# Pacing of the GpSimd row scatter with a small memset after each indirect DMA, and a compacted constant table that frees the SBUF for it

A Trainium2 kernel in raw Bass, reviewed for correctness before it was run.

## The reference

~~~python
import numpy as np
import jax
import jax.numpy as jnp
def _softmax(x, axis=-1):
    return jax.nn.softmax(x, axis=axis)
def _gelu(x):
    return jax.nn.gelu(x, approximate=True)
def _silu(x):
    return jax.nn.silu(x)
def _sigmoid(x):
    return jax.nn.sigmoid(x)
def _layernorm(x, axis=-1, eps=1e-05):
    m = jnp.mean(x, axis=axis, keepdims=True)
    v = jnp.var(x, axis=axis, keepdims=True)
    return (x - m) / jnp.sqrt(v + eps)
def _scatter_add(tgt, idx, src, axis=0):
    return tgt.at[idx].add(src)
def _segment_sum(src, seg, n):
    return jax.ops.segment_sum(src, seg, n)
kernel_name = 'mk_macaron_d1_jaxref_r8_b676f5'
def setup_inputs(seed: int=0):
    np.random.seed(seed)
    _w = jnp.asarray
    def _L0_attn_setup():
        import jax, jax.numpy as jnp
        import numpy as np
        import math
        B, S, D, H, DH = (4, 256, 128, 8, 64)
        SCALE = 1.0 / math.sqrt(DH)
        EPS = 1e-08
        def _xavier(key, shape, gain):
            std = gain * np.sqrt(2.0 / (shape[0] + shape[1]))
            return (jax.random.normal(key, shape, jnp.float32) * std).astype(jnp.float32)
        def _stable_lse(a, b):
            m = jnp.maximum(a, b)
            return m + jnp.log1p(jnp.exp(-jnp.abs(a - b)))
        key = jax.random.key(seed)
        ks = jax.random.split(key, 7)
        return {'x': jax.random.normal(ks[0], (B, S, D), jnp.float32), 'W_q': _xavier(ks[1], (H * DH, D), 0.1), 'W_k': _xavier(ks[2], (H * DH, D), 0.1), 'W_v': _xavier(ks[3], (D, D), 1.0), 'W_alpha_w': jax.random.normal(ks[4], (H * DH, D), jnp.float32) * 0.01, 'W_alpha_b': jnp.ones((H * DH,), jnp.float32), 'W_o': _xavier(ks[5], (D, D), 0.1)}
    _L0_attn_in = _L0_attn_setup()
    def _L0_ffn_setup():
        import jax, jax.numpy as jnp
        import numpy as np
        LATENT = 128
        LEAF_W = 64
        DEPTH = 4
        N_LEAVES = 2 ** DEPTH
        N_NODES = 2 ** DEPTH - 1
        B, S = (4, 256)
        def _fff_params(key, prefix):
            ks = jax.random.split(key, 4)
            d, h, l, n = (LATENT, LEAF_W, N_LEAVES, N_NODES)
            s_in = 1.0 / np.sqrt(d).astype(np.float32)
            s_h = 1.0 / np.sqrt(h).astype(np.float32)
            return {f'{prefix}_node_w': jax.random.normal(ks[0], (n, d), jnp.float32) * s_in, f'{prefix}_node_b': jax.random.normal(ks[1], (n,), jnp.float32) * s_in, f'{prefix}_w1': jax.random.normal(ks[2], (l, d, h), jnp.float32) * s_in, f'{prefix}_b1': jnp.zeros((l, h), jnp.float32), f'{prefix}_w2': jax.random.normal(ks[3], (l, h, d), jnp.float32) * s_h, f'{prefix}_b2': jnp.zeros((l, d), jnp.float32)}
        def _fff(x, node_w, node_b, w1, b1, w2, b2):
            Bx, Sx, D = x.shape
            xf = x.reshape(-1, D)
            N = xf.shape[0]
            cur = jnp.zeros((N,), jnp.int32)
            for _ in range(DEPTH):
                pw = node_w[cur]
                score = jnp.einsum('nd,nd->n', xf, pw) + node_b[cur]
                cur = 2 * cur + 1 + (score >= 0).astype(jnp.int32)
            leaf = cur - N_NODES
            sel = jax.nn.one_hot(leaf, N_LEAVES, dtype=xf.dtype)
            hidden_all = jax.nn.relu(jnp.einsum('nd,ldh->lnh', xf, w1) + b1[:, None, :])
            hidden = hidden_all * sel.T[:, :, None]
            out = jnp.einsum('lnh,lho->no', hidden, w2) + sel @ b2
            return out.reshape(Bx, Sx, D)
        key = jax.random.key(seed)
        kx, kq, kk, kv = jax.random.split(key, 4)
        inp = {'x': jax.random.normal(kx, (B, S, LATENT), jnp.float32)}
        inp.update(_fff_params(kq, 'q'))
        inp.update(_fff_params(kk, 'k'))
        inp.update(_fff_params(kv, 'v'))
        return inp
    _L0_ffn_in = _L0_ffn_setup()
    _d = {'L0_attn_x': _L0_attn_in['x'], 'L0_attn_W_q': _L0_attn_in['W_q'], 'L0_attn_W_k': _L0_attn_in['W_k'], 'L0_attn_W_v': _L0_attn_in['W_v'], 'L0_attn_W_alpha_w': _L0_attn_in['W_alpha_w'], 'L0_attn_W_alpha_b': _L0_attn_in['W_alpha_b'], 'L0_attn_W_o': _L0_attn_in['W_o'], 'L0_ffn_q_node_w': _L0_ffn_in['q_node_w'], 'L0_ffn_q_node_b': _L0_ffn_in['q_node_b'], 'L0_ffn_q_w1': _L0_ffn_in['q_w1'], 'L0_ffn_q_b1': _L0_ffn_in['q_b1'], 'L0_ffn_q_w2': _L0_ffn_in['q_w2'], 'L0_ffn_q_b2': _L0_ffn_in['q_b2'], 'L0_ffn_k_node_w': _L0_ffn_in['k_node_w'], 'L0_ffn_k_node_b': _L0_ffn_in['k_node_b'], 'L0_ffn_k_w1': _L0_ffn_in['k_w1'], 'L0_ffn_k_b1': _L0_ffn_in['k_b1'], 'L0_ffn_k_w2': _L0_ffn_in['k_w2'], 'L0_ffn_k_b2': _L0_ffn_in['k_b2'], 'L0_ffn_v_node_w': _L0_ffn_in['v_node_w'], 'L0_ffn_v_node_b': _L0_ffn_in['v_node_b'], 'L0_ffn_v_w1': _L0_ffn_in['v_w1'], 'L0_ffn_v_b1': _L0_ffn_in['v_b1'], 'L0_ffn_v_w2': _L0_ffn_in['v_w2'], 'L0_ffn_v_b2': _L0_ffn_in['v_b2']}
    _x0 = _d['L0_attn_x']
    _d['L0_attn_x'] = jax.random.normal(jax.random.fold_in(jax.random.key(seed), 1), (8, 1024, 128), dtype=_x0.dtype)
    del _x0
    return _d
def reference(L0_attn_x, L0_attn_W_q, L0_attn_W_k, L0_attn_W_v, L0_attn_W_alpha_w, L0_attn_W_alpha_b, L0_attn_W_o, L0_ffn_q_node_w, L0_ffn_q_node_b, L0_ffn_q_w1, L0_ffn_q_b1, L0_ffn_q_w2, L0_ffn_q_b2, L0_ffn_k_node_w, L0_ffn_k_node_b, L0_ffn_k_w1, L0_ffn_k_b1, L0_ffn_k_w2, L0_ffn_k_b2, L0_ffn_v_node_w, L0_ffn_v_node_b, L0_ffn_v_w1, L0_ffn_v_b1, L0_ffn_v_w2, L0_ffn_v_b2):
    def _L0_attn_ref(x, W_q, W_k, W_v, W_alpha_w, W_alpha_b, W_o):
        import jax, jax.numpy as jnp
        import numpy as np
        import math
        B, S, D, H, DH = (4, 256, 128, 8, 64)
        SCALE = 1.0 / math.sqrt(DH)
        EPS = 1e-08
        def _xavier(key, shape, gain):
            std = gain * np.sqrt(2.0 / (shape[0] + shape[1]))
            return (jax.random.normal(key, shape, jnp.float32) * std).astype(jnp.float32)
        def _stable_lse(a, b):
            m = jnp.maximum(a, b)
            return m + jnp.log1p(jnp.exp(-jnp.abs(a - b)))
        Bx, Sx, _ = x.shape
        q = (x @ W_q.T).reshape(Bx, Sx, H, DH)
        k = (x @ W_k.T).reshape(Bx, Sx, H, DH)
        v = x @ W_v.T
        b = (q * k).sum(-1) * SCALE
        alpha = (x @ W_alpha_w.T + W_alpha_b).reshape(Bx, Sx, H, DH)
        a = -jax.nn.softplus(alpha).sum(-1)
        vs = jnp.sign(v)
        vs = jnp.where(vs == 0, jnp.ones_like(vs), vs)
        vl = jnp.log(jnp.abs(v) + EPS)
        ln0 = b[:, 0]
        nm0 = b[:, 0, :, None] + vl[:, 0, None, :]
        sg0 = jnp.broadcast_to(vs[:, 0, None, :], nm0.shape)
        y0 = (sg0 * jnp.exp(nm0 - ln0[..., None])).sum(-2)
        def step(carry, inp):
            ln, nm, sg = carry
            a_t, b_t, vl_t, vs_t = inp
            ln = _stable_lse(a_t + ln, b_t)
            dec = a_t[..., None] + nm
            new = b_t[..., None] + vl_t[:, None, :]
            m = jnp.maximum(dec, new)
            ssum = sg * jnp.exp(dec - m) + vs_t[:, None, :] * jnp.exp(new - m)
            nsg = jnp.sign(ssum)
            nsg = jnp.where(nsg == 0, jnp.ones_like(nsg), nsg)
            nm = m + jnp.log(jnp.abs(ssum) + EPS)
            y = (nsg * jnp.exp(nm - ln[..., None])).sum(-2)
            return ((ln, nm, nsg), y)
        xs = (jnp.moveaxis(a[:, 1:], 1, 0), jnp.moveaxis(b[:, 1:], 1, 0), jnp.moveaxis(vl[:, 1:], 1, 0), jnp.moveaxis(vs[:, 1:], 1, 0))
        _, ys = jax.lax.scan(step, (ln0, nm0, sg0), xs)
        y = jnp.concatenate([y0[:, None, :], jnp.moveaxis(ys, 0, 1)], axis=1)
        return y @ W_o.T
    def _L0_ffn_ref(x, q_node_w, q_node_b, q_w1, q_b1, q_w2, q_b2, k_node_w, k_node_b, k_w1, k_b1, k_w2, k_b2, v_node_w, v_node_b, v_w1, v_b1, v_w2, v_b2):
        import jax, jax.numpy as jnp
        import numpy as np
        LATENT = 128
        LEAF_W = 64
        DEPTH = 4
        N_LEAVES = 2 ** DEPTH
        N_NODES = 2 ** DEPTH - 1
        B, S = (4, 256)
        def _fff_params(key, prefix):
            ks = jax.random.split(key, 4)
            d, h, l, n = (LATENT, LEAF_W, N_LEAVES, N_NODES)
            s_in = 1.0 / np.sqrt(d).astype(np.float32)
            s_h = 1.0 / np.sqrt(h).astype(np.float32)
            return {f'{prefix}_node_w': jax.random.normal(ks[0], (n, d), jnp.float32) * s_in, f'{prefix}_node_b': jax.random.normal(ks[1], (n,), jnp.float32) * s_in, f'{prefix}_w1': jax.random.normal(ks[2], (l, d, h), jnp.float32) * s_in, f'{prefix}_b1': jnp.zeros((l, h), jnp.float32), f'{prefix}_w2': jax.random.normal(ks[3], (l, h, d), jnp.float32) * s_h, f'{prefix}_b2': jnp.zeros((l, d), jnp.float32)}
        def _fff(x, node_w, node_b, w1, b1, w2, b2):
            Bx, Sx, D = x.shape
            xf = x.reshape(-1, D)
            N = xf.shape[0]
            cur = jnp.zeros((N,), jnp.int32)
            for _ in range(DEPTH):
                pw = node_w[cur]
                score = jnp.einsum('nd,nd->n', xf, pw) + node_b[cur]
                cur = 2 * cur + 1 + (score >= 0).astype(jnp.int32)
            leaf = cur - N_NODES
            sel = jax.nn.one_hot(leaf, N_LEAVES, dtype=xf.dtype)
            hidden_all = jax.nn.relu(jnp.einsum('nd,ldh->lnh', xf, w1) + b1[:, None, :])
            hidden = hidden_all * sel.T[:, :, None]
            out = jnp.einsum('lnh,lho->no', hidden, w2) + sel @ b2
            return out.reshape(Bx, Sx, D)
        q = _fff(x, q_node_w, q_node_b, q_w1, q_b1, q_w2, q_b2)
        k = _fff(x, k_node_w, k_node_b, k_w1, k_b1, k_w2, k_b2)
        v = _fff(x, v_node_w, v_node_b, v_w1, v_b1, v_w2, v_b2)
        scale = 1.0 / np.sqrt(LATENT).astype(np.float32)
        attn = jax.nn.softmax(jnp.einsum('bqd,bkd->bqk', q, k) * scale, axis=-1)
        return jnp.einsum('bqk,bkd->bqd', attn, v)
    x = L0_attn_x
    x = x + 0.5 * _L0_ffn_ref(_layernorm(x, axis=-1), L0_ffn_q_node_w, L0_ffn_q_node_b, L0_ffn_q_w1, L0_ffn_q_b1, L0_ffn_q_w2, L0_ffn_q_b2, L0_ffn_k_node_w, L0_ffn_k_node_b, L0_ffn_k_w1, L0_ffn_k_b1, L0_ffn_k_w2, L0_ffn_k_b2, L0_ffn_v_node_w, L0_ffn_v_node_b, L0_ffn_v_w1, L0_ffn_v_b1, L0_ffn_v_w2, L0_ffn_v_b2)
    x = x + _L0_attn_ref(_layernorm(x, axis=-1), L0_attn_W_q, L0_attn_W_k, L0_attn_W_v, L0_attn_W_alpha_w, L0_attn_W_alpha_b, L0_attn_W_o)
    x = x + 0.5 * _L0_ffn_ref(_layernorm(x, axis=-1), L0_ffn_q_node_w, L0_ffn_q_node_b, L0_ffn_q_w1, L0_ffn_q_b1, L0_ffn_q_w2, L0_ffn_q_b2, L0_ffn_k_node_w, L0_ffn_k_node_b, L0_ffn_k_w1, L0_ffn_k_b1, L0_ffn_k_w2, L0_ffn_k_b2, L0_ffn_v_node_w, L0_ffn_v_node_b, L0_ffn_v_w1, L0_ffn_v_b1, L0_ffn_v_w2, L0_ffn_v_b2)
    return x
_drawn_inputs = setup_inputs
def setup_inputs(seed=0):
    import zlib
    import numpy as np
    out = dict(_drawn_inputs(seed))
    spreads = {'L0_attn_W_alpha_b': (1.0, 0.6),
     'L0_ffn_q_b1': (0.0, 0.8),
     'L0_ffn_q_b2': (0.0, 0.8),
     'L0_ffn_k_b1': (0.0, 0.8),
     'L0_ffn_k_b2': (0.0, 0.8),
     'L0_ffn_v_b1': (0.0, 0.705),
     'L0_ffn_v_b2': (0.0, 0.388)}
    factors = {'L0_attn_W_q': 173.2,
     'L0_attn_W_k': 64.0,
     'L0_ffn_q_node_w': 7.2,
     'L0_ffn_q_node_b': 8.0,
     'L0_ffn_q_w1': 8.0,
     'L0_ffn_q_w2': 6.968,
     'L0_ffn_k_node_w': 7.017,
     'L0_ffn_k_node_b': 8.0,
     'L0_ffn_k_w1': 8.0,
     'L0_ffn_k_w2': 7.061,
     'L0_ffn_v_node_b': 3.609,
     'L0_attn_W_alpha_w': 8.0}
    for name, (base, spread) in spreads.items():
        noise = np.random.default_rng([zlib.crc32(name.encode()), seed]).standard_normal(out[name].shape)
        drawn = base * np.exp(spread * noise) if base else spread * noise
        out[name] = jnp.asarray(drawn.astype(out[name].dtype))
    for name, factor in factors.items():
        out[name] = (out[name] * factor).astype(out[name].dtype)
    return out
~~~

## The kernel before

This version passed the check below.

Parts that the change does not touch are left out, as marked.

~~~python
from contextlib import ExitStack
import concourse.bass as bass
from concourse import mybir
P = 128
D = 128
S = 1024
NB = 8
GB = 4
NG = NB // GB
TB = S // P
NT = GB * TB
NF = 3
NL = 16
FL = NF * NL
HID = 64
NN = NL - 1
N45 = NF * NN
SLOTS = -(-(NT + NL - 1) // 4) * 4
QUADS = SLOTS // 4
NQ = NF * QUADS
WCOL = 196
H = 8
DH = 64
HD = H * DH
GH = GB * H
RING = 3
LN_EPS = 1e-5
EPS = 1e-8
ATT_SCALE = 1.0 / float(D) ** 0.5
MIX_SCALE = 1.0 / float(DH) ** 0.5
FAR = -1.0e30
ALU = mybir.AluOpType
ACT = mybir.ActivationFunctionType
F32 = mybir.dt.float32
F32R = mybir.dt.float32r
BF16 = mybir.dt.bfloat16
I32 = mybir.dt.int32
AX_X = mybir.AxisListType.X
FORDER = (1, 0, 2)
C = 32
CQ = P // C
C_ID = 0
C_THR = C_ID + P
C_RST16 = C_THR + NT
C_SLOT = C_RST16 + FL
C_F16 = C_SLOT + 1
C_TS = C_F16 + NF
C_BLK = C_TS + C
C_ROWS = C_BLK + CQ
C_OWN = C_ROWS + CQ
C_ONE = C_OWN + GH * CQ
C_KEPT = C_ONE + 1
C_NEGL = C_KEPT
C_SEL = C_NEGL + P
C_END = C_SEL + H * P
COST = {
    "PE": dict(rturn=0.45, node=0.9, tot=0.22, leaft=0.1, place=0.8, xt=0.45, h=0.9, y=0.9, keys=0.45, query=0.12,
               score=0.66, tp=0.44, pv=0.88, mt=0.45, mv=0.66, z=0.88, mq=0.66, mk=0.66, ma=0.9, tok=0.45, ut=0.9,
               wb=0.9, ends=2.0, pb=0.9, st=0.45, yb=2.4),
    "ACT": dict(rsq=0.5, rturn=0.6, xt=0.6, relu=1.1, yo=0.6, keys=0.6, query=0.28, expo=1.3, pt=0.6, msq=0.5, mth=0.6,
                sq=0.6, abs=0.6, exp=0.63, ln=0.63, zc=0.6, enter=0.4, wch=0.45, ends=0.4, turned=2.6, before=0.6,
                ra=1.1, rb=1.1),
    "DVE": dict(rstat=3.2, rroot=0.7, norm=2.2, rbias=0.55, tree=1.0, cum=1.2, base=0.9, slots=0.6, table=0.2,
                place=1.7, mixw=5.0, keys=0.63, query=0.24, peak=1.35, pt=0.63, xt=0.63, yo=0.63, rturn=0.63, inv=0.15, o=0.3, mstat=3.2, mroot=0.7,
                xn=1.1, mtl=0.63, vsign=1.3, qk=1.3, dec=1.3, tokc=0.65, rmax=2.4, rsum=2.4, first=0.5, wcl=1.1,
                scan=1.6, sum=2.2, zero=0.2, states=0.7, mout=0.65),
    "POOL": dict(scat=2.5, fetch=1.0, val=1.0, len=1.9, pend=2.0, prods=2.0, blocks=1.1),
    "SP": dict(w=2.6, x=0.5, y=0.5, mixw=3.0, dout=0.5, din=7.6, out=0.5),
}
EITHER = ("ACT", "DVE")
SEEN = {"PE": 0.25, "ACT": 0.1, "DVE": 0.1, "POOL": 0.1, "SP": 2.3}
RSUM = 4
RMAX = 3
TURN = 0.22
SPELL = 3.4
LOW, HIGH, GAP = 0.2, 0.7, 0.6
RANK = {"route": (0, 1, 0, 1), "scatter": (0, 1, 2, 3), "leaves": (0, 1, 2, 1), "attention": (0, 1, 2, 2), "project": (0, 1), "recur": (0, 1)}
class Use:
    def __init__(self, bank, number, prior):
        self.bank, self.number, self.prior = bank, number, prior
class Banks:
    def __init__(self):
        self.number = [0] * 8
        self.latest = [[] for _ in range(8)]
        self.free = [0.0] * 8
        self.uses, self.of, self.since = {}, {}, {}
        self.attention = False
    def take(self, key, now):
        if key[0] == "s":
            choice = [(2 * p, 2 * p + 1) for p in range(2)]
        else:
            choice = [(b,) for b in ((4, 5, 6, 7) if self.attention else (4, 5, 6, 7, 0, 1, 2, 3))]
        choice = [c for c in choice if all(self.free[b] is not None and self.free[b] <= now for b in c)]
        if not choice:
            return False
        banks = min(choice, key=lambda c: max(self.free[b] for b in c))
        self.since[key] = max(self.free[b] for b in banks)
# ... lines 98 to 397 left out
class Waits:
    def __init__(self, e):
        self.e, self.seen = e, {}
    def wait_ge(self, sem, value):
        if value > self.seen.get(sem.name, 0):
            self.seen[sem.name] = value
            self.e.wait_ge(sem, value)
class Own:
    def __init__(self, sem):
        self.sem, self.n = sem, 0
# ... lines 408 to 410 left out
def build_kernel(nc, io):
    ctx = ExitStack()
    def sb(name, shape, dt):
        return ctx.enter_context(nc.sbuf_tensor(name, shape, dt))
    def sem(name):
        return ctx.enter_context(nc.semaphore(name))
    order, uses, turns = plan()
    pairs = [ctx.enter_context(nc.psum_tensor(f"pair{i}", [P, 2, 512], F32)) for i in range(2)]
    singles = [ctx.enter_context(nc.psum_tensor(f"one{i}", [P, 512], F32)) for i in range(4)]
    bank_ap = [pairs[0][:, 0, :], pairs[0][:, 1, :], pairs[1][:, 0, :], pairs[1][:, 1, :]] + [t[:] for t in singles]
    s_full = [sem(f"s_full{b}") for b in range(8)]
    s_empty = [sem(f"s_empty{b}") for b in range(8)]
    def ps(u):
        return bank_ap[u.bank]
    def pair_ps(u):
        return pairs[u.bank // 2]
    def empty(*key):
        u = uses[key]
        return s_empty[u.bank], u.number
    def full(*key):
        u = uses[key]
        return s_full[u.bank], u.number
    xs = {(g, f): nc.dram_tensor(f"xs{g}{f}", [SLOTS * P, D], F32, kind="Internal").ap() for g in range(NG) for f in range(NF)}
    ys = {(g, f): nc.dram_tensor(f"ys{g}{f}", [SLOTS * P, D], F32, kind="Internal").ap() for g in range(NG) for f in range(NF)}
    cst = sb("cst", [P, C_KEPT], F32)
    ident = cst[:, C_ID:C_ID + P]
    negl = sb("negl", [P, P], BF16)
    ones = sb("ones", [P, P], BF16)
    tsmask = cst[:, C_TS:C_TS + C]
    blk = cst[:, C_BLK:C_BLK + CQ]
    rows = cst[:, C_ROWS:C_ROWS + CQ]
    own_rows = cst[:, C_OWN:C_OWN + GH * CQ].rearrange("p (k c) -> p k c", c=CQ)
    sel = sb("sel", [P, H, P], F32R)
    nodew = sb("nodew", [P, N45], F32)
    nodeb = sb("nodeb", [P, N45], F32)
    wq_h = sb("wq_h", [P, 3 * HD], F32R)
    wq_l = sb("wq_l", [P, 3 * HD], F32R)
    wv_h = sb("wv_h", [P, D], F32R)
    wv_l = sb("wv_l", [P, D], F32R)
    wo = sb("wo", [P, D], F32)
    ab = sb("ab", [P, HD], F32R)
    one_r = sb("one_r", [P, 1], F32R)
    X = sb("X", [P, NB * TB, D], F32)
    XH = [sb(f"XH{g}", [P, NT, D], F32) for g in range(NG)]
    bits = sb("bits", [P, NT, N45], BF16)
    spot = sb("spot", [P, NL * NT], F32)
    restart = sb("restart", [P, NL * NT], BF16)
    oh_room = sb("oh", [P, FL * NT // 2], F32)
    cum_room = sb("cum", [P, FL * NT // 2], F32)
    oh = oh_room[:].bitcast(BF16)
    cum = cum_room[:].bitcast(BF16)
    stats = sb("stats", [P, TB, 6], F32)
    mv = sb("mv", [P, NT, 2], F32)
    rstd = sb("rstd", [P, 3 * NT], F32)
    sm = sb("sm", [P, 4, FL], F32)
    smi = sb("smi", [P, 2, NL], I32)
    first_slot = sb("first_slot", [P, FL], BF16)
    pos = [sb(f"pos{g}", [P, NF, NT], I32) for g in range(NG)]
    leaf = [sb(f"leaf{g}", [1, NF, SLOTS], I32) for g in range(NG)]
    xq = [sb(f"xq{i}", [P, 4, D], F32) for i in range(RING)]
    wl = [sb(f"wl{i}", [P, 4, WCOL], F32) for i in range(RING)]
    xt = [sb(f"xt{i}", [P, 4, P], F32) for i in range(2)]
    hid = [sb(f"hid{i}", [HID + 1, 4, P], F32) for i in range(2)]
    yo = [sb(f"yo{i}", [P, 4, D], F32) for i in range(2)]
    rxt = [t[:, 0:4 * P].rearrange("p (a b) -> p a b", b=P) for t in (oh_room, cum_room)]
    raw = [sb(f"raw{i}", [P, D], F32) for i in range(5)]
    v = [sb(f"v{i}", [P, TB, D], F32) for i in range(2)]
    kh = [sb(f"kh{i}", [P, S], F32R) for i in range(2)]
    kl = [sb(f"kl{i}", [P, S], F32R) for i in range(2)]
    qh = [sb(f"qh{i}", [P, P], F32R) for i in range(2)]
    ql = [sb(f"ql{i}", [P, P], F32R) for i in range(2)]
    pr = [sb(f"pr{i}", [P, S], F32) for i in range(2)]
    pt = [sb(f"pt{i}", [P, 4, P], F32) for i in range(3)]
    st = [sb(f"st{i}", [P, 4], F32) for i in range(4)]
    mt_h = sb("mt_h", [P, 512], F32R)
    mt_l = sb("mt_l", [P, 512], F32R)
    m_mv = sb("m_mv", [P, NT, 2], F32)
    m_rs = sb("m_rs", [P, 3 * NT], F32)
    xm = sb("xm", [P, 512], F32)
    sp = [sb(f"sp{i}", [P, HD], F32) for i in range(3)]
    tok = [sb("tok_a", [P, TB, GH], F32), sb("tok_b", [P, TB, GH], F32)]
    wc = sb("wc", [P, TB, C], F32)
    wc_h = sb("wc_h", [P, TB * C], F32R)
    wc_l = sb("wc_l", [P, TB * C], F32R)
    run = sb("run", [P, TB, C], F32)
    enter = sb("enter", [P, TB, GH], F32)
    last = wc[:].rearrange("p i (h c) -> p i h c", c=CQ)
    HW = TB * C
    room = [sb("room_a", [P, 4 * HW], F32), sb("room_b", [P, 5 * HW], F32), sb("room_c", [P, 4 * HW], F32), sb("room_d", [P, 4 * HW], F32)]
    sa, sbb, smx = room[0][0:GH, 0:S], room[1][0:GH, 0:S], room[2][0:GH, 0:S]
    zeros, staged, bias_row = room[0][:], room[1][:, 0:C_END - C_KEPT], room[3][0:1, 0:128]
    span = [room[0][:], room[1][:, HW:5 * HW]]
    half_sum = room[1][:, 0:HW]
    ends = room[2]
    first = room[2][:, 0:HW].rearrange("p (i t) -> p i t", t=C)
    gsum = room[3]
    prods_end = room[0][:].rearrange("p (k i c) -> p k i c", k=GH, i=TB)
    states = room[1][:, 0:S + 1]
    turned = room[2][:].rearrange("p (i b c h) -> p i b c h", i=TB, b=GB, c=CQ)
    before = room[1][:, 0:S].rearrange("p (i d) -> p i d", d=D)
    prods = room[0][:].rearrange("p (i c t) -> p i c t", i=TB, c=CQ)
    diagonal = [room[2][:, k * 512:(k + 1) * 512].rearrange("p (i c t) -> p i c t", i=4, c=CQ) for k in range(2)]
    wd = [nc.dram_tensor(f"wd{m}", [GH, S], F32, kind="Internal").ap() for m in range(NG)]
    s_x = [sem(f"s_x{b}") for b in range(NB)]
    s_const = sem("s_const")
    s_mixw = sem("s_mixw")
    s_zeroed = {(g, f): sem(f"s_zeroed{g}{f}") for g in range(NG) for f in range(NF)}
    s_scat = {(g, f): sem(f"s_scat{g}{f}") for g in range(NG) for f in range(NF)}
    s_xq = [sem(f"s_xq{i}") for i in range(RING)]
    s_wl = [[sem(f"s_wl{i}_{q}") for q in range(4)] for i in range(RING)]
    s_yst = [sem(f"s_yst{i}") for i in range(2)]
    s_raw = [sem(f"s_raw{i}") for i in range(5)]
    s_val = [sem(f"s_val{i}") for i in range(2)]
    s_out = sem("s_out")
    s_wout = sem("s_wout")
    s_win = sem("s_win")
    s_var = sem("s_var")
    s_mvar = sem("s_mvar")
    s_norm = sem("s_norm")
    s_cum = sem("s_cum")
    s_base = sem("s_base")
    s_slot = sem("s_slot")
    s_pos = sem("s_pos")
    s_negmax = sem("s_negmax")
    s_xm = sem("s_xm")
    s_tok = [sem("s_tok_a"), sem("s_tok_b")]
    s_ra = sem("s_ra")
    s_rb = sem("s_rb")
    s_decay = sem("s_decay")
    s_uin = sem("s_uin")
    s_wcz = sem("s_wcz")
    s_zero = sem("s_zero")
    s_wch = sem("s_wch")
    s_wcl = sem("s_wcl")
    s_run = sem("s_run")
    s_last = sem("s_last")
    s_half = sem("s_half")
    s_const_ok = sem("s_const_ok")
    s_memset = sem("s_memset")
    s_mixw_ok = sem("s_mixw_ok")
    s_vec = sem("s_vec")
    s_rstd = sem("s_rstd")
    s_mrstd = sem("s_mrstd")
    s_kh = sem("s_kh")
    s_qh = sem("s_qh")
    s_mth = sem("s_mth")
    s_soft = sem("s_soft")
    s_turned = sem("s_turned")
    s_ea = sem("s_ea")
    s_eb = sem("s_eb")
    s_act = sem("s_act")
    s_pv = sem("s_pv")
    s_len = sem("s_len")
    s_pend = sem("s_pend")
    s_prods = sem("s_prods")
    s_block = sem("s_block")
    n_q = GB * TB
    gathers = fetch_order()
    n_raw = len(gathers)
    fetched = {what: r for r, what in enumerate(gathers)}
    def raw_no(j, f, i):
        return j * n_raw + fetched[f, i]
    def raw_turn(j, r):
        f, i = gathers[r]
        return ("q", j, i) if f == 0 else ("k", j, i // TB, (i % TB) // 4)
    def sync(e):
        w = Waits(e)
        ids = {}
        def load_x(j, k):
            g, (fi, u) = j % 2, divmod(k, QUADS)
            f, kk = FORDER[fi], j * NQ + k
            if k >= RING:
                w.wait_ge(*full("xt", j, k - RING))
            elif j:
                w.wait_ge(*full("xt", j - 1, NQ - RING + k))
            w.wait_ge(s_scat[g, f], 16 * NT * (j // 2 + 1))
            c0 = u * 4 * P
            e.dma_start(xq[kk % RING][:], xs[g, f][c0:c0 + 4 * P].rearrange("(t p) d -> p t d", p=P)).then_inc(s_xq[kk % RING], 16)
        def load_w(j, k):
            g, (fi, u) = j % 2, divmod(k, QUADS)
            f, kk = FORDER[fi], j * NQ + k
            if u % 2 == 0:
                w.wait_ge(*empty("leaf", j, f))
                _, ids[k] = nc.values_load_multi_w_load_instructions(
                    leaf[g][0:1, f, u * 4:u * 4 + 8], engines=[mybir.EngineType.SP], min_val=0, max_val=FL - 1,
                    skip_runtime_bounds_check_because="the table is clamped to its 48 rows where it is made")
            row, q0 = (ids[k - 1], 4) if u % 2 else (ids[k], 0)
            if k >= RING:
                w.wait_ge(*full("y", j, k - RING))
            elif j:
                w.wait_ge(*full("y", j - 1, NQ - RING + k))
            for q in range(4):
                e.dma_start(wl[kk % RING][:, q, :], io["wp"][bass.ds(row[q0 + q], 1)].rearrange("o p c -> p (o c)")).then_inc(s_wl[kk % RING][q], 16)
        def store_y(j, k):
            g, (fi, u) = j % 2, divmod(k, QUADS)
            kk, c0 = j * NQ + k, u * 4 * P
            w.wait_ge(*empty("y", j, k))
            e.dma_start(ys[g, FORDER[fi]][c0:c0 + 4 * P].rearrange("(t p) d -> p t d", p=P), yo[kk % 2][:]).then_inc(s_yst[kk % 2], 16)
        xv = io["x"].rearrange("b (t p) d -> p (b t) d", p=P)
        out = io["out"].rearrange("b (t p) d -> p (b t) d", p=P)
        e.dma_start(cst[:], io["cst"][:, 0:C_KEPT]).then_inc(s_const, 16)
        e.dma_start(staged, io["cst"][:, C_KEPT:C_END]).then_inc(s_const, 16)
        for g in range(NG):
            for b in range(g * GB, (g + 1) * GB):
                e.dma_start(X[:, b * TB:(b + 1) * TB, :], xv[:, b * TB:(b + 1) * TB, :]).then_inc(s_x[b], 16)
                if b == 0:
                    e.dma_start(nodew[:], io["nodew"]).then_inc(s_const, 16)
                    e.dma_start(nodeb[:], io["nodeb"].partition_broadcast(P)).then_inc(s_const, 16)
            w.wait_ge(s_memset, 1)
            for f in FORDER:
                zv = xs[g, f].rearrange("(n p r) d -> n p (r d)", p=P, r=8)
                for n in range(SLOTS // 8):
                    e.dma_start(zv[n], zeros).then_inc(s_zeroed[g, f], 16)
        for step, *a in order["SP"]:
            if step == "w":
                load_w(*a)
            elif step == "x":
                load_x(*a)
            elif step == "y":
                store_y(*a)
            elif step == "mixw":
                v0 = v[0][:].rearrange("p t d -> p (t d)")
                v1 = v[1][:].rearrange("p t d -> p (t d)")
                e.dma_start(wo[:], io["wo"]).then_inc(s_mixw, 16)
                e.dma_start(v1[:, 512:640], io["wv"]).then_inc(s_mixw, 16)
                e.dma_start(v1[0:1, 640:1024], io["alpha_b"][:, 0:384]).then_inc(s_mixw, 16)
                e.dma_start(bias_row, io["alpha_b"][:, 384:512]).then_inc(s_mixw, 16)
                e.dma_start(v0, io["wqka"][:, 0:1024]).then_inc(s_mixw, 16)
                e.dma_start(v1[:, 0:512], io["wqka"][:, 1024:1536]).then_inc(s_mixw, 16)
            elif step == "dout":
                m = a[0]
                w.wait_ge(s_decay, m + 1)
                e.dma_start(wd[m], sa).then_inc(s_wout, 16)
            elif step == "din":
                m = a[0]
                w.wait_ge(s_wout, 16 * (m + 1))
                if m:
                    w.wait_ge(*full("e", m - 1, GB - 1))
                for b in range(GB):
                    for c in range(CQ):
                        p0 = b * 32 + c * H
                        e.dma_start(wc[p0:p0 + H], wd[m][b * H:(b + 1) * H].rearrange("h (i c t) -> c h i t", i=TB, c=CQ)[c]).then_inc(s_win, 16)
            elif step == "out":
                j, b = a
                g = j % 2
                c = slice((g * GB + b) * TB, (g * GB + b + 1) * TB)
                w.wait_ge(*empty("o", j, b * TB + TB - 1))
                e.dma_start(out[:, c, :], X[:, c, :]).then_inc(s_out, 16)
        w.wait_ge(s_out, 16 * NB)
    def gpsimd(e):
        w = Waits(e)
        def fetch(j, rr):
            f, i = gathers[rr]
            g, r = j % 2, raw_no(j, f, i)
            fi = FORDER.index(f)
            if r >= 5:
                w.wait_ge(*full(*raw_turn((r - 5) // n_raw, (r - 5) % n_raw)))
            kk = j * NQ + (fi + 1) * QUADS - 1
            w.wait_ge(s_yst[kk % 2], 16 * (kk // 2 + 1))
            w.wait_ge(s_yst[(kk - 1) % 2], 16 * ((kk - 1) // 2 + 1))
            e.indirect_dma_start(
                raw[r % 5][:], None, ys[g, f],
                bass.IndirectOffsetOnAxis(ap=pos[g][:, f, i:i + 1], axis=0)).then_inc(s_raw[r % 5], 16)
        def fetch_v(j, b, i):
            g, bb = j % 2, j * GB + b
            kk = j * NQ + NQ - 1
            w.wait_ge(s_yst[kk % 2], 16 * (kk // 2 + 1))
            w.wait_ge(s_yst[(kk - 1) % 2], 16 * ((kk - 1) // 2 + 1))
            w.wait_ge(s_mixw_ok, 1)
            if bb >= 2:
                w.wait_ge(*full("o", (bb - 2) // GB, (bb - 2) % GB * TB + TB - 1))
            e.indirect_dma_start(
                v[bb % 2][:, i, :], None, ys[g, 2],
                bass.IndirectOffsetOnAxis(ap=pos[g][:, 2, b * TB + i:b * TB + i + 1], axis=0)).then_inc(s_val[bb % 2], 16)
        def lengths(m, n):
            b, hh = divmod(n, 2)
            if n == 0:
                w.wait_ge(s_wout, 16 * (m + 1))
                w.wait_ge(*empty("ut", m))
            elif n == 1:
                w.wait_ge(*full("ut", m))
            else:
                w.wait_ge(s_half, 2 * GB * m + n - 1)
                w.wait_ge(s_last, 2 * GB * m + n - 1)
            h0 = b * H + hh * 4
            e.tensor_tensor(span[hh].rearrange("p (h i t) -> p h i t", h=4, i=TB),
                            tsmask.unsqueeze(1).unsqueeze(1).to_broadcast([P, 4, TB, C]),
                            enter[:, :, h0:h0 + 4].rearrange("p i h -> p h i").unsqueeze(3).to_broadcast([P, 4, TB, C]),
                            ALU.mult).then_inc(s_len, 1)
        def blocks(m, n):
            if n >= 2:
                w.wait_ge(*full("yb", m, n - 2))
            g4 = gsum[:, n * 4 * C:(n + 1) * 4 * C].rearrange("p (i t) -> p i t", t=C)
            e.tensor_tensor(diagonal[n % 2], g4.unsqueeze(2).to_broadcast([P, 4, CQ, C]),
                            blk.unsqueeze(1).unsqueeze(3).to_broadcast([P, 4, CQ, C]), ALU.mult).then_inc(s_block, 1)
        for step, *a in order["POOL"]:
            if step == "scat":
                j, fi, i0 = a
                g, f = j % 2, FORDER[fi]
                w.wait_ge(s_pos, 3 * j + fi + 1)
                w.wait_ge(s_zeroed[g, f], 16 * (SLOTS // 8))
                for i in range(i0, i0 + 2):
                    e.indirect_dma_start(
                        xs[g, f], bass.IndirectOffsetOnAxis(ap=pos[g][:, f, i:i + 1], axis=0),
                        XH[g][:, i, :], None).then_inc(s_scat[g, f], 16)
            elif step == "fetch":
                fetch(*a)
            elif step == "val":
                fetch_v(*a)
            elif step == "len":
                lengths(*a)
            elif step == "pend":
                m = a[0]
                w.wait_ge(s_half, 2 * GB * (m + 1))
                w.wait_ge(s_last, 2 * GB * (m + 1))
                w.wait_ge(s_run, m + 1)
                e.tensor_tensor(prods_end, own_rows.unsqueeze(2).to_broadcast([P, GH, TB, CQ]),
                                run[:, :, C - 1].unsqueeze(1).unsqueeze(3).to_broadcast([P, GH, TB, CQ]), ALU.mult).then_inc(s_pend, 1)
            elif step == "prods":
                m = a[0]
                w.wait_ge(*full("pb", m, 0))
                w.wait_ge(*full("pb", m, 1))
                e.tensor_tensor(prods, run[:].unsqueeze(2).to_broadcast([P, TB, CQ, C]),
                                rows.unsqueeze(1).unsqueeze(3).to_broadcast([P, TB, CQ, C]), ALU.mult).then_inc(s_prods, 1)
            elif step == "blocks":
                m, n = a
                w.wait_ge(*full("st", m, 0))
                w.wait_ge(*full("st", m, 1))
                blocks(m, n)
    def scalar(e):
        e.preload_act_table_set("natural_log_exp_and_others")
        w = Waits(e)
        own = Own(s_act)
        def flat(t):
            return t[:].rearrange("p a b -> p (a b)")
        def turn_r(j, hb, q):
            u = uses["rx", j, hb, q]
            w.wait_ge(*full("rx", j, hb, q))
            if j and hb == 0:
                w.wait_ge(s_pos, 3 * j)
            e.copy(rxt[q].rearrange("p a b -> p (a b)"), ps(u)).then_inc(s_empty[u.bank], 1)
        def turn_x(j, k):
            kk = j * NQ + k
            w.wait_ge(*full("xt", j, k))
            if k >= 2:
                w.wait_ge(*full("h", j, k - 2))
            elif j:
                w.wait_ge(*full("h", j - 1, NQ - 2 + k))
            e.copy(flat(xt[kk % 2]), ps(uses["xt", j, k])).then_inc(s_empty[uses["xt", j, k].bank], 1)
        def query(j, n):
            nn = j * n_q + n
            w.wait_ge(*full("q", j, n))
            if nn >= 2:
                w.wait_ge(*full("s", (nn - 2) // n_q, (nn - 2) % n_q))
            e.copy(qh[nn % 2][:], ps(uses["q", j, n])[:, 0:P]).then_inc(s_qh, 1)
        def keys(j, b, half):
# ... lines 767 to 910 left out
    def vector(e):
        w = Waits(e)
        own = Own(s_vec)
        def flat(t):
            return t[:].rearrange("p a b -> p (a b)")
# ... lines 916 to 983 left out
        e.memset(zeros, 0.0).then_inc(s_memset, 1)
        e.memset(ones[:], 1.0)
        e.memset(restart[:], 1.0).then_inc(*own.next())
        e.memset(ab[:].bitcast(F32), 0.0).then_inc(*own.next())
# ... lines 988 to 999 left out
        setup = own.n
        cnt, ci, posf = sm[:, 0, :], sm[:, 1, :], sm[:, 2, NL:NL + NT]
        c16, l3 = sm[0:SLOTS, 2, 0:NL], sm[0:SLOTS, 3, 0:NF]
        def tree(f, s):
            mine = bits[:, :, f * NN:(f + 1) * NN]
            path = cum[:, f * NL * NT:f * NL * NT + NT * 14].rearrange("p (i n) -> p i n", n=14)
            if s == 0:
                e.tensor_copy(path[:, :, 1], mine[:, :, 0]).then_inc(*own.next())
# ... lines 1008 to 1015 left out
            if s == 1:
                out = oh[:, f * NL * NT:(f + 1) * NL * NT].rearrange("p (l two i) -> p l two i", two=2, i=NT)
                prev = path[:, :, 6:14].rearrange("p i l -> p l i")
                w.wait_ge(own.sem, own.n)
# ... lines 1020 to 1023 left out
        for step, *a in order["DVE"]:
# ... lines 1025 to 1053 left out
            elif step == "cum":
                j, f = a
                sl = slice(f * NL * NT, (f + 1) * NL * NT)
                follow("tree")
                e.tensor_tensor_scan(cum[:, sl], restart[:], oh[:, sl], 0.0, ALU.mult, ALU.add).then_inc(s_cum, 1)
            elif step == "base":
                j, f = a
                u = uses["tot", j, f]
                sl = slice(f * NL, (f + 1) * NL)
                rows_i, slots_i = smi[:, 0, :], smi[:, 1, :]
                w.wait_ge(*full("tot", j, f))
                e.tensor_scalar(rows_i, ps(u)[:, 0:NL], float(P - 1), None, ALU.add).then_inc(s_empty[u.bank], 1)
                w.wait_ge(*empty("tot", j, f))
                e.tensor_scalar(slots_i, rows_i, 7, None, ALU.logical_shift_right).then_inc(*own.next())
                w.wait_ge(own.sem, own.n)
                e.tensor_copy(cnt[:, sl], slots_i).then_inc(*own.next())
                w.wait_ge(own.sem, own.n)
                e.tensor_tensor_scan(ci[:, sl], cst[:, C_RST16:C_RST16 + NL], cnt[:, sl], 0.0, ALU.mult, ALU.add).then_inc(*own.next())
                marks["base", f] = own.n
                w.wait_ge(own.sem, own.n)
                e.tensor_tensor(first_slot[:, sl], ci[:, sl], cnt[:, sl], ALU.subtract).then_inc(s_base, 1)
            elif step == "slots":
                j, f = a
                follow(("base", f))
                e.tensor_scalar(c16, ci[0:SLOTS, f * NL:(f + 1) * NL], cst[0:SLOTS, C_SLOT:C_SLOT + 1], None, ALU.is_le).then_inc(*own.next())
                w.wait_ge(own.sem, own.n)
                e.reduce_sum(l3[:, f:f + 1], c16, AX_X).then_inc(*own.next())
                w.wait_ge(own.sem, own.n)
                e.tensor_scalar(l3[:, f:f + 1], l3[:, f:f + 1], float(NL - 1), float(f * NL), ALU.min, ALU.add).then_inc(s_slot, 1)
            elif step == "table":
                j, f = a
# ... lines 1085 to 1087 left out
            elif step == "place":
# ... lines 1089 to 1092 left out
                e.tensor_tensor(z, ps(u).rearrange("p (l i) -> p l i", i=NT),
                                oh[:, f * NL * NT:(f + 1) * NL * NT].rearrange("p (l i) -> p l i", i=NT), ALU.mult).then_inc(s_empty[u.bank], 1)
                w.wait_ge(*empty("place", j, f))
                e.reduce_sum(posf, z.rearrange("p l i -> p i l"), AX_X).then_inc(*own.next())
# ... lines 1097 to 1315 left out
    def tensor(e):
        w = Waits(e)
        def begin(*key):
            for p in uses[key].prior:
                w.wait_ge(s_empty[p.bank], p.number)
            for _ in range(turns.get(key, 0)):
                e.matmul(ps(uses[key]), ones[:], restart[:], start=True, stop=True)
            return ps(uses[key])
        def done(i, *key):
# ... lines 1325 to 1393 left out
        for step, *a in order["PE"]:
# ... lines 1395 to 1404 left out
            elif step == "tot":
# ... lines 1406 to 1409 left out
                w.wait_ge(s_cum, 3 * j + FORDER.index(f) + 1)
                rows_to = cum[:, f * NL * NT:(f + 1) * NL * NT].rearrange("p (l i) -> p l i", i=NT)
                done(e.matmul(tot[:, 0:NL], ones[:], rows_to[:, :, NT - 1], start=True, stop=True), "tot", j, f)
            elif step == "leaft":
                j, f = a
# ... lines 1415 to 1417 left out
            elif step == "place":
                j, f = a
                sl = slice(f * NL * NT, (f + 1) * NL * NT)
                bank = begin("place", j, f)
                w.wait_ge(s_cum, 3 * j + FORDER.index(f) + 1)
                e.matmul(bank, negl[:], oh[:, sl], start=True, stop=False)
                e.matmul(bank, ones[:], cum[:, sl], start=False, stop=False)
                w.wait_ge(s_base, 3 * j + FORDER.index(f) + 1)
                done(e.matmul(bank, ones[:], first_slot[:, f * NL:(f + 1) * NL].unsqueeze(2).to_broadcast([P, NL, NT]),
                              start=False, stop=True), "place", j, f)
            elif step == "xt":
# ... lines 1429 to 1518 left out
            elif step == "ends":
                m, b = a
                bank = begin("e", m, b)
                w.wait_ge(s_last, 2 * GB * m + 2 * b + 2)
                w.wait_ge(*empty("z", m, 2 * b + 1))
                out = bank[:, 0:HW].rearrange("p (h i c) -> p i h c", h=H, i=TB)
                for i in range(TB):
                    t = e.matmul(out[:, i], XH[m][:, b * TB + i, :], last[:, i], start=True, stop=True)
                done(t, "e", m, b)
            elif step == "pb":
                m, q = a
                bank = begin("pb", m, q)
                w.wait_ge(s_pend, m + 1)
                done(e.matmul(bank, cst[:, C_ONE:C_ONE + 1].to_broadcast([P, P]),
                              room[0][:, q * 512:(q + 1) * 512], start=True, stop=True), "pb", m, q)
            elif step == "st":
                m, q = a
                bank = begin("st", m, q)
                w.wait_ge(s_turned, m + 1)
                for k in range(4):
                    t = e.transpose(bank[:, k * D:(k + 1) * D], room[2][:, (q * 4 + k) * P:(q * 4 + k + 1) * P], ident)
                done(t, "st", m, q)
            elif step == "yb":
                m, n = a
                b, half = divmod(n, 2)
                bank = begin("yb", m, n)
                w.wait_ge(*empty("st", m, half))
                w.wait_ge(s_prods, m + 1)
                w.wait_ge(s_block, 2 * GB * m + n + 1)
                r = slice(b * 32, (b + 1) * 32)
                for k in range(4):
                    e.matmul(bank[:, k * D:(k + 1) * D], diagonal[n % 2][:, k].rearrange("p c t -> p (c t)"),
                             XH[m][:, n * 4 + k, :], start=(k == 0), stop=False)
                for k in range(4):
                    i = half * 4 + k
                    t = e.matmul(bank[:, k * D:(k + 1) * D], prods[r, i].rearrange("p c t -> p (c t)"), before[r, i, :],
                                 start=False, stop=(k == 3))
                done(t, "yb", m, n)
    block = ctx.enter_context(nc.Block())
    block.sync(sync)
    block.scalar(scalar)
    block.vector(vector)
    block.gpsimd(gpsimd)
    block.tensor(tensor)
    ctx.close()
def constants():
    import numpy as np
    c = np.zeros((P, C_END), np.float32)
    c[:, C_ID:C_ID + P] = np.eye(P)
    c[:, C_NEGL:C_NEGL + P] = -np.tril(np.ones((P, P)))
    c[:, C_THR:C_THR + NT] = np.arange(NT) * P
    r16 = np.ones((NF, NL))
    r16[:, 0] = 0
    c[:, C_RST16:C_RST16 + FL] = r16.reshape(-1)
    c[:, C_SLOT] = np.arange(P)
    c[:, C_F16:C_F16 + NF] = np.arange(NF) * NL
    p = np.arange(P)
    c[:, C_TS:C_TS + C] = p[:, None] % C == np.arange(C)
    c[:, C_BLK:C_BLK + CQ] = p[:, None] // C == np.arange(CQ)
    c[:, C_ROWS:C_ROWS + CQ] = p[:, None] % 32 // H == np.arange(CQ)
    c[:, C_ONE] = 1.0
    sel = np.zeros((P, H, CQ, C), np.float32)
    own = np.zeros((P, GH, CQ), np.float32)
    for b in range(GB):
        for q in range(CQ):
            for h in range(H):
                sel[b * 32 + q * H + h, h, q] = 1.0
                own[b * 32 + q * H + h, b * H + h, q] = 1.0
    c[:, C_SEL:C_SEL + H * P] = sel.reshape(P, -1)
    c[:, C_OWN:C_OWN + GH * CQ] = own.reshape(P, -1)
    return c
def kernel(**inputs):
    import numpy as np
    import concourse.bacc as bacc
    from concourse.bass_utils import run_bass_kernel_spmd
    a = {k[3:]: np.asarray(v) for k, v in inputs.items()}
    fs = "qkv"
    wp = np.zeros((FL, P, WCOL), np.float32)
    for n, f in enumerate(fs):
        s = slice(n * NL, (n + 1) * NL)
        wp[s, :, 0:HID] = a[f"ffn_{f}_w1"]
        wp[s, 0:HID, HID:HID + D] = a[f"ffn_{f}_w2"]
        wp[s, HID, HID:HID + D] = a[f"ffn_{f}_b2"]
        wp[s, 0:HID, HID + D] = a[f"ffn_{f}_b1"]
    arrays = {
        "x": a["attn_x"],
        "cst": constants(),
        "nodew": np.ascontiguousarray(np.concatenate([a[f"ffn_{f}_node_w"] for f in fs], 0).T),
        "nodeb": np.concatenate([a[f"ffn_{f}_node_b"] for f in fs], 0),
        "wp": wp,
        "wqka": np.ascontiguousarray(np.concatenate([a["attn_W_q"], a["attn_W_k"], a["attn_W_alpha_w"]], 0).T),
        "wv": np.ascontiguousarray(a["attn_W_v"].T),
        "wo": np.ascontiguousarray(a["attn_W_o"].T),
        "alpha_b": a["attn_W_alpha_b"].reshape(1, HD),
    }
    nc = bacc.Bacc("TRN2", target_bir_lowering=False, num_devices=1)
    io = {}
    for k, v in arrays.items():
        io[k] = nc.dram_tensor(f"in_{k}", v.shape, mybir.dt.from_np(v.dtype), kind="ExternalInput").ap()
    io["out"] = nc.dram_tensor("out_x", (NB, S, D), F32, kind="ExternalOutput").ap()
    build_kernel(nc, io)
    r = run_bass_kernel_spmd(nc, [{f"in_{k}": v for k, v in arrays.items()}], core_ids=[0])
    return r.results[0]["out_x"]
~~~

## The change

The scatter of normalised rows into leaf-sorted slots issues 32 indirect DMAs per tree and pass from GpSimd. The new version spaces them out: after each one, GpSimd clears a small scratch tile and waits for its own clear to finish before issuing the next. To make room for the scratch tile, the constant table drops two columns groups that are no longer used and keeps one reset row of 16 entries instead of three.

~~~diff
--- before.py
+++ after.py
@@ -39,13 +39,11 @@
 FORDER = (1, 0, 2)
 C = 32
 CQ = P // C
 C_ID = 0
-C_THR = C_ID + P
-C_RST16 = C_THR + NT
-C_SLOT = C_RST16 + FL
-C_F16 = C_SLOT + 1
-C_TS = C_F16 + NF
+C_RST16 = C_ID + P
+C_SLOT = C_RST16 + NL
+C_TS = C_SLOT + 1
 C_BLK = C_TS + C
 C_ROWS = C_BLK + CQ
 C_OWN = C_ROWS + CQ
 C_ONE = C_OWN + GH * CQ
@@ -466,8 +464,9 @@
     smi = sb("smi", [P, 2, NL], I32)
     first_slot = sb("first_slot", [P, FL], BF16)
     pos = [sb(f"pos{g}", [P, NF, NT], I32) for g in range(NG)]
     leaf = [sb(f"leaf{g}", [1, NF, SLOTS], I32) for g in range(NG)]
+    pause = sb("pause", [P, 64], F32)
     xq = [sb(f"xq{i}", [P, 4, D], F32) for i in range(RING)]
     wl = [sb(f"wl{i}", [P, 4, WCOL], F32) for i in range(RING)]
     xt = [sb(f"xt{i}", [P, 4, P], F32) for i in range(2)]
     hid = [sb(f"hid{i}", [HID + 1, 4, P], F32) for i in range(2)]
@@ -560,8 +559,9 @@
     s_eb = sem("s_eb")
     s_act = sem("s_act")
     s_pv = sem("s_pv")
     s_len = sem("s_len")
+    s_pause = sem("s_pause")
     s_pend = sem("s_pend")
     s_prods = sem("s_prods")
     s_block = sem("s_block")
     n_q = GB * TB
@@ -658,8 +658,9 @@
                 e.dma_start(out[:, c, :], X[:, c, :]).then_inc(s_out, 16)
         w.wait_ge(s_out, 16 * NB)
     def gpsimd(e):
         w = Waits(e)
+        own = Own(s_pause)
         def fetch(j, rr):
             f, i = gathers[rr]
             g, r = j % 2, raw_no(j, f, i)
             fi = FORDER.index(f)
@@ -712,8 +713,10 @@
                 for i in range(i0, i0 + 2):
                     e.indirect_dma_start(
                         xs[g, f], bass.IndirectOffsetOnAxis(ap=pos[g][:, f, i:i + 1], axis=0),
                         XH[g][:, i, :], None).then_inc(s_scat[g, f], 16)
+                    e.memset(pause[:], 0.0).then_inc(*own.next())
+                    w.wait_ge(own.sem, own.n)
             elif step == "fetch":
                 fetch(*a)
             elif step == "val":
                 fetch_v(*a)
@@ -1565,14 +1568,10 @@
     import numpy as np
     c = np.zeros((P, C_END), np.float32)
     c[:, C_ID:C_ID + P] = np.eye(P)
     c[:, C_NEGL:C_NEGL + P] = -np.tril(np.ones((P, P)))
-    c[:, C_THR:C_THR + NT] = np.arange(NT) * P
-    r16 = np.ones((NF, NL))
-    r16[:, 0] = 0
-    c[:, C_RST16:C_RST16 + FL] = r16.reshape(-1)
+    c[:, C_RST16 + 1:C_RST16 + NL] = 1.0
     c[:, C_SLOT] = np.arange(P)
-    c[:, C_F16:C_F16 + NF] = np.arange(NF) * NL
     p = np.arange(P)
     c[:, C_TS:C_TS + C] = p[:, None] % C == np.arange(C)
     c[:, C_BLK:C_BLK + CQ] = p[:, None] // C == np.arange(CQ)
     c[:, C_ROWS:C_ROWS + CQ] = p[:, None] % 32 // H == np.arange(CQ)
~~~

## The check

The check is the build for the chip, then a run in the instruction-level simulator with its race detector on. The run must end, and the outputs must be finite and agree with the reference within bounds. The ways it can end:

A. it passes
B. a data race: two accesses to the same memory (SBUF, PSUM or DRAM) that nothing orders, a PSUM bank conflict among them
C. a semaphore race: a wait that different increments can meet, or an increment or clear that is not ordered with a wait and can change what the wait sees
D. deadlock or hang: instructions wait on each other for ever, whether the build finds the cycle, the simulator stops, or the run times out
E. NaN or inf turns up in an output or on the way
F. wrong values: finite, but they differ from the reference by more than the check allows
G. a read of memory that was never written or still holds another tile's data, or an access out of bounds
H. the build refuses the kernel: no space, an operand or instruction that the hardware rules do not allow, or a check of the builder such as low-precision accumulation
I. the chip stops the program with an error

## The review, before the run

**Scratch tile `pause`.** Only `e.memset(pause[:], 0.0).then_inc(*own.next())` writes it, and nothing reads it. The next memset comes after `w.wait_ge(own.sem, own.n)`, so consecutive writes are ordered by a completed semaphore. It has its own allocation and aliases no `room` slice. No race here.

**Semaphore `s_pause`.** It is incremented only by this memset, one per trip, and waited on only by GpSimd. There are 2 trips per `scat` step, 32 per tree, 96 per pass and 384 over four passes. The nth wait asks for n after n increments were issued, provided `Own.next()` counts by one as VectorE's identical use assumes. `Waits` remembers by `sem.name`, and each value is larger than the last, so no wait is skipped. The wait depends only on the instruction just before it, so it cannot close a cycle with another engine. The kernel holds roughly 110 semaphores, below the 256 on the core, of which some are reserved.

**Scatter protocol.** `s_scat` still gets 16 per DMA. Its reader waits for `16 * NT * (j // 2 + 1)`, which is 512 and then 1024 and matches 32 DMAs per visit. The waits on `s_pos` and `s_zeroed` still precede the loop. The memset does not touch `pos`, `XH` or `xs`. Delay alone changes no order, because every consumer waits on a semaphore and `plan()` is not altered.

**Name clash.** `own` is new inside `gpsimd`, whose body is fully visible. Nothing else there uses that name; `own_rows` is distinct.

**SBUF space.** This is the tightest resource. Summing the tiles gives about 212,700 bytes per partition before padding. The Trainium skill's SBUF page gives about 208 KiB usable, or 212,992 bytes, so an extra 256 bytes might not fit without a saving.
- Old `cst`: 128+32+48+1+3+32+4+4+128+1 = 381 floats, or 1524 bytes.
- New `cst`: 128+16+1+32+4+4+128+1 = 314 floats, or 1256 bytes.
- Padded to 32 bytes these are 1536 and 1280, a saving of 256, exactly the size of `pause` at 64 floats. Padding to 64 or 128 gives the same figure; without padding the saving is 268.

The total is therefore no larger than in the version that fitted.

**Constant table.** `C_RST16` is now 16 wide. The visible reader is `cst[:, C_RST16:C_RST16 + NL]`, also 16 wide and the same slice for every tree. `c[:, C_RST16 + 1:C_RST16 + NL] = 1.0` leaves entry 0 at zero, so the scan gets the same 0,1,…,1 as before. `C_SLOT`, `C_TS`, `C_BLK`, `C_ROWS`, `C_OWN` and `C_ONE` are all derived by chaining and filled by name. `C_END - C_KEPT` is still 128 + 1024 = 1152, so `staged` fits its 1280-float room and both constant loads cover the table. All offsets stay 4-byte aligned.

**Removed names.** A leftover use of `C_THR` or `C_F16` would stop the build, and a leftover `C_RST16 + FL` slice would read wrong constants. In the visible code, `base` gets its slot counts from a shift by 7 and `slots` adds `float(f * NL)` directly, which are the jobs those columns would have done. No visible line needs them.

**Legality and numerics.** A GpSimd memset of an SBUF fp32 tile is ordinary and touches no PSUM. No arithmetic in the data path changes.

The place that deserves the least trust is the removal of constants, since parts of the VectorE program are not shown. Next comes the SBUF budget, which balances by the count above.

Chances: A 93%, B 1%, C 1%, D 1%, E 0.5%, F 1%, G 0.5%, H 1.5%, I 0.5%.

Forecast: A

## The result

The version passed the check.

## An earlier try

An earlier version of this change failed with a data race:

~~~text
RaceCondition: Single-core race (core 0)
WRITE(pause) without proper synchronization with prior op WRITE(pause) which is Pool instruction #6, but this WRITE is only synchronized with Pool instructions through #4.
Prior Instruction I-12665 :  PL Memset out=[dt.float32@pause_set:[[64, 128], [1, 64]]] mode=Const constant=0 
Current Instruction I-12669 :  PL Memset out=[dt.float32@pause_set:[[64, 128], [1, 64]]] mode=Const constant=0 
~~~

From that version to this one:

~~~diff
--- before.py
+++ after.py
@@ -554,18 +554,19 @@
     s_qh = sem("s_qh")
     s_mth = sem("s_mth")
     s_soft = sem("s_soft")
     s_turned = sem("s_turned")
     s_ea = sem("s_ea")
     s_eb = sem("s_eb")
     s_act = sem("s_act")
     s_pv = sem("s_pv")
     s_len = sem("s_len")
+    s_pause = sem("s_pause")
     s_pend = sem("s_pend")
     s_prods = sem("s_prods")
     s_block = sem("s_block")
     n_q = GB * TB
     gathers = fetch_order()
     n_raw = len(gathers)
     fetched = {what: r for r, what in enumerate(gathers)}
     def raw_no(j, f, i):
         return j * n_raw + fetched[f, i]
@@ -652,18 +653,19 @@
             elif step == "out":
                 j, b = a
                 g = j % 2
                 c = slice((g * GB + b) * TB, (g * GB + b + 1) * TB)
                 w.wait_ge(*empty("o", j, b * TB + TB - 1))
                 e.dma_start(out[:, c, :], X[:, c, :]).then_inc(s_out, 16)
         w.wait_ge(s_out, 16 * NB)
     def gpsimd(e):
         w = Waits(e)
+        own = Own(s_pause)
         def fetch(j, rr):
             f, i = gathers[rr]
             g, r = j % 2, raw_no(j, f, i)
             fi = FORDER.index(f)
             if r >= 5:
                 w.wait_ge(*full(*raw_turn((r - 5) // n_raw, (r - 5) % n_raw)))
             kk = j * NQ + (fi + 1) * QUADS - 1
             w.wait_ge(s_yst[kk % 2], 16 * (kk // 2 + 1))
             w.wait_ge(s_yst[(kk - 1) % 2], 16 * ((kk - 1) // 2 + 1))
@@ -706,19 +708,20 @@
             if step == "scat":
                 j, fi, i0 = a
                 g, f = j % 2, FORDER[fi]
                 w.wait_ge(s_pos, 3 * j + fi + 1)
                 w.wait_ge(s_zeroed[g, f], 16 * (SLOTS // 8))
                 for i in range(i0, i0 + 2):
                     e.indirect_dma_start(
                         xs[g, f], bass.IndirectOffsetOnAxis(ap=pos[g][:, f, i:i + 1], axis=0),
                         XH[g][:, i, :], None).then_inc(s_scat[g, f], 16)
-                    e.memset(pause[:], 0.0)
+                    e.memset(pause[:], 0.0).then_inc(*own.next())
+                    w.wait_ge(own.sem, own.n)
             elif step == "fetch":
                 fetch(*a)
             elif step == "val":
                 fetch_v(*a)
             elif step == "len":
                 lengths(*a)
             elif step == "pend":
                 m = a[0]
                 w.wait_ge(s_half, 2 * GB * (m + 1))
~~~

## Which parts matter

Each of these was run through the same check:

- the change without its part at lines 43 to 47 (from `C_THR = C_ID + P`) of the kernel before: was refused by the build ("AssertionError: ran out of SBUF while allocating tensor room_d (dt.float32[128, 1024]); need 4096B, have 3872B (base=225472, top=229344) /   line 1620, in kernel: build_kernel(nc, io) /   line 500, in build_kernel: room = [sb("room_a", [P, 4 * HW], F32), sb("room_b", [P, 5 * HW], F32), sb("room_c", [P, 4 * HW], F32), sb("room_d", [P, 4 * HW], F32)]")
- the change without its part at lines 716 to 716 (from `elif step == "fetch":`) of the kernel before: passed the check

## Why

The change has two halves: a memset with a wait after each scatter DMA, and a smaller constant table that pays for the memset's tile. The shown runs settle both.

**Ordering of the memsets.** Every trip of the scatter loop writes the same tile, `pause`. The earlier try had a bare `e.memset(pause[:], 0.0)`, and the check refused it: "WRITE(pause) without proper synchronization with prior op WRITE(pause) which is Pool instruction #6, but this WRITE is only synchronized with Pool instructions through #4." Both writes are on GpSimd, so program order on one engine did not count as ordering. The Trainium skill's GPSIMD page says likewise that completion gates whatever waits on the instruction's semaphore and does not hold back the next Pool instruction.

This version attaches `.then_inc(*own.next())` and follows it with `w.wait_ge(own.sem, own.n)`. Each memset has therefore completed before GpSimd issues anything after the wait. An increment without the wait would leave consecutive writes unordered in the same way (not run).

**Counts.** `s_pause` is incremented by this memset alone. Each `scat` step has two trips, and the reader of `s_scat` counts `NT` = 32 DMAs per tree and visit. That gives 3 × 32 × 4 = 384 increments over four passes, and the nth wait asks for n. A private semaphore keeps this exact. One shared with the scatter DMAs would mix increments of 16 with increments of 1 (not run).

**No cycle.** The wait needs only the memset directly before it on the same engine, and that memset waits for no other engine. `s_scat`, `s_pos` and `s_zeroed` are used as before.

**Space.** Leaving the old offsets in place made the build stop: "need 4096B, have 3872B (base=225472, top=229344)". That is 224 bytes short at `room_d`, the last tile. The table shrinks from 381 to 314 floats, 1524 to 1256 bytes. At 32-byte padding this saves 256 bytes, so `room_d` would fit with 32 bytes to spare. The margin is inferred from those figures. The table's new offsets are thus a required part of the change: dropping one 128-byte column group alone would not cover the shortfall (not run).

**Constants.** `base` reads `cst[:, C_RST16:C_RST16 + NL]` for every tree, which is 16 columns, so one row of 16 serves all three. The other offsets are chained and filled by name. `C_END - C_KEPT` stays at 1152, within the 1280 floats of `staged`'s room. A surviving use of `C_THR` or `C_F16` on the build path would have raised a name error. The build and the value check both passed, so the lines left out do not depend on the removed columns in a way the check can see.

**What is not settled.** The version without the memset and wait in the loop also passed, so the pause is not needed to pass this check. No run shows timing, so whether it has any useful effect is unknown. The message does not itemise SBUF, so the 32-byte padding rule is an inference.

## On a chip

The simulator pass does not show what the pauses do to speed on a chip. The Trainium skill's SBUF page says GpSimd and VectorE in a 2-port mode exclude each other from a shared port pair, so the added memsets could block VectorE work or be blocked by it. No chip run is shown.

## The review in hindsight

The forecast was right. Two steps decided it.

The first closed the race: "The next memset comes after `w.wait_ge(own.sem, own.n)`, so consecutive writes are ordered by a completed semaphore." The earlier try, which lacked exactly this, failed with a write-after-write race on `pause`.

The second closed the space question: "Padded to 32 bytes these are 1536 and 1280, a saving of 256, exactly the size of `pause` at 64 floats." The run without the new offsets was refused 224 bytes short, so the saving was indeed needed, and this version's pass shows that it sufficed. The review's budget also stands up. It counted about 212,700 bytes against 212,992, while the tool reports a top of 229344. Subtracting a 16 KiB reserve from that top gives 212,960, so the two limits roughly agree if the reserve lies below the tiles, which the message does not state.

The review placed least trust in the removed constants because of lines not printed, and the pass closes that for what was checked. No real flaw is found in its reasoning.

## What to carry to other kernels

A scratch write added to a GpSimd loop is still a write: repeating it on the same tile needs a wait on its completion or an explicit drain, even when one GpSimd queue issues every write. Give it a private semaphore so that the nth wait asks for n. When SBUF is nearly full, add up the padded bytes of the new tile and of whatever was shrunk to pay for it, since a 256-byte tile here decided whether the build succeeded. When columns leave a packed table, check the width of every slice that reads it.
